# A change to a kernel

A Trainium2 kernel in raw Bass. Each change is traced through the code before it is run; then its result is given, and at the end why.

## The inputs

From the reference program:

~~~python
kernel_name = 'mk_recurrent_d1_jaxref_r8_88a42d'
~~~

The reference program's inputs, by name, type and shape:

~~~text
L0_attn_hidden_states: float32 [8, 512, 256]
L0_attn_Wq: float32 [256, 32, 64]
L0_attn_bq: float32 [32, 64]
L0_attn_Wk: float32 [256, 8, 64]
L0_attn_bk: float32 [8, 64]
L0_attn_Wv: float32 [256, 8, 64]
L0_attn_bv: float32 [8, 64]
L0_attn_Wo: float32 [32, 64, 256]
L0_attn_bo: float32 [256]
L0_attn_sinks: float32 [32]
L0_ffn_weight: float32 [256, 256]
L0_ffn_weight_scale: float32 []
L0_ffn_bias: float32 [256]
~~~

## The kernel

This version passes the check below. Parts that the changes do not touch are left out, as marked.

~~~python
from contextlib import ExitStack
import numpy as np
import concourse.bass as bass
import concourse.mybir as mybir
F32 = mybir.dt.float32
F32R = mybir.dt.float32r
BF16 = mybir.dt.bfloat16
U32 = mybir.dt.uint32
ALU = mybir.AluOpType
ACT = mybir.ActivationFunctionType
AX = mybir.AxisListType
P = 128
BATCH, SEQ, M = 8, 512, 256
HEADS, KV, D = 32, 8, 64
GROUP = HEADS // KV
TILES = SEQ // P
KT = M // P
QW = GROUP * D
ROT = QW + D
PW = ROT + D
HW = 2 * D
NR = 2 * GROUP
QKW = GROUP * HW + 3 * D
DV = D + 1
WINDOW = 128
WAVELENGTH = 150000.0
SCALE = D ** -0.25
LN_EPS = 1e-5
FP8_MAX, SCALE_EPS = 448.0, 1e-7
MASKED = -1e30
LOWEST = -3e38
EXPONENT_BITS = 0x7F800000
FP8_MIN_NORMAL = 2.0 ** -6
ROUND_TO_4_BITS = 1.5 * 2.0 ** 20
NP = 6
SIGMOID_LOWEST = -87.0
CHUNK = 1536
W_CHUNKS, O_CHUNKS = 2 * KT, 4
N_CHUNKS = W_CHUNKS + O_CHUNKS + 1
BLOCKS = [[k for k in (t - 1, t + 1, t) if 0 <= k < TILES] for t in range(TILES)]
FIRST = [sum(len(b) for b in BLOCKS[:t]) for t in range(TILES + 1)]
CUT = [sum(len(b) - 1 for b in BLOCKS[:t]) for t in range(TILES + 1)]
NB, NCUT = FIRST[-1], CUT[-1]
def at(eng, sem, per, step, k):
    if isinstance(step, int) and per * step + k <= 0:
        return
    eng.wait_ge(sem, step * per + k)
def stand_apart(eng, passed):
    eng.sem_inc(passed, 1)
def back(step, q, n):
    return (step, q - n) if q >= n else (step - 1, q - n + TILES)
def of_group(tensor, group, width):
    return tensor[:, group * width:(group + 1) * width] if isinstance(group, int) else \
        tensor[:, bass.ds(group * width, width)]
def filling(k, q):
    return (k + 2) * TILES + q if k is not None and k < 0 else None
# ... lines 57 to 69 left out
def gated_window_attention(nc, x, w_qkv, b_qkv, w_o, b_o, sinks, w_ffn, w_scale, b_ffn, rope_cos, rope_sin, out):
    x_t = x.rearrange("b (t p) m -> b p t m", p=P)
    out_t = out.rearrange("b (t p) m -> b p t m", p=P)
    with ExitStack() as ctx:
        def sb(name, shape, dt):
            return ctx.enter_context(nc.sbuf_tensor(name, shape, dt))
# ... lines 76 to 117 left out
        v = sb("v", [P, 2, TILES, DV], F32)
        qT_full = sb("qT_full", [P, TILES, GROUP * P], F32R)
        qT_high = sb("qT_high", [P, TILES, GROUP * P], F32R)
        neg_parts = sb("neg_parts", [P, TILES, NR], F32R)
        own_rows = sb("own_rows", [NR, GROUP], F32)
        kT_high = sb("kT_high", [P, 2, SEQ], F32R)
        kT_low = sb("kT_low", [P, 2, SEQ], F32R)
        junk = sb("junk", [P, 2, 3 * P], BF16)
# ... lines 126 to 136 left out
        def bank(name):
            return ctx.enter_context(nc.psum_tensor(name, [P, 512], F32))
        ring = [bank(f"ring{i}") for i in range(3)]
        score = [bank(f"score{i}") for i in range(2)]
        pv_bank = bank("pv_bank")
        acc = [bank(f"acc{i}") for i in range(2)]
        pv = pv_bank[:, 0:GROUP * DV].rearrange("p (h d) -> p h d", h=GROUP)
        def sem(name):
            return ctx.enter_context(nc.semaphore(name))
# ... lines 146 to 196 left out
        s_qfull_pe = sem("qfull_pe")
        s_qfull_done = sem("qfull_done")
        s_kT_pe = sem("kT_pe")
        s_kT_done = sem("kT_done")
        s_max_turned_pe = sem("max_turned_pe")
        s_qhigh_done = sem("qhigh_done")
        s_max_rows_done = sem("max_rows_done")
        s_max_pe = sem("max_pe")
        s_max_done = sem("max_done")
        s_small_self = sem("small_self")
        s_mh_done = sem("mh_done")
# ... lines 208 to 222 left out
        stage_in = [ctx.enter_context(nc.semaphore(f"stage_in{j}")) for j in range(2)]
# ... lines 224 to 235 left out
        FFN_CHUNK = W_CHUNKS
        def staged(n):
            width = chunks[n][1].shape[-1]
            return stage[:, (n % 2) * CHUNK:(n % 2) * CHUNK + width]
        @block.sync
        def _(sp):
            def load_x(n):
                if n >= 2:
                    sp.wait_ge(s_ln_done, n - 1)
                buf, got = (x_in, s_x_got) if n % 2 == 0 else (gate, s_x_odd_got)
                sp.dma_start(buf[:, :, :], x_t[n % BATCH]).then_inc(got, 16)
            def load_chunk(n):
                if n >= 2:
                    sp.wait_ge(s_w_lo_done, n - 1)
                sp.dma_start(staged(n), chunks[n][0]).then_inc(stage_in[n % 2], 16)
# ... lines 251 to 267 left out
            def result(n, j, x_b, out_b):
                sp.dma_start(x_res[:, :, :], x_b[:, 2 * j:2 * j + 2, :]).then_inc(s_res_got, 16)
                sp.wait_ge(s_fin_done, n * 2 + (j + 1))
                if out_b is not None:
                    sp.dma_start(out_b[:, 2 * j:2 * j + 2, :], x_res[:, :, :]).then_inc(s_out_put, 16)
                    sp.wait_ge(s_out_put, n * 32 + (16 * j - 16))
                    if not isinstance(n, int):
                        stand_apart(sp, s_sp_passed)
# ... lines 276 to 292 left out
        def _(pool):
# ... lines 294 to 317 left out
            def rstd_of(n):
                pool.wait_ge(s_ln_stat, n + 1)
                nc.gpsimd.tensor_tensor(var_eps[:, :], moments[:, :, 1], eps[:, :], ALU.add).then_inc(s_ln_eps, 1)
                pool.wait_ge(s_ln_eps, n + 1)
                nc.gpsimd.tensor_tensor(rstd[:, :], var_eps[:, :], minus_half[:, :], ALU.pow).then_inc(s_ln_rstd, 1)
# ... lines 323 to 340 left out
            def split_lo(a, q, par):
                at(pool, s_hi_done, 2 * TILES, a, 2 * q + 2)
                parts = qk_parts[:, par, q, 0:(GROUP + 1) * HW].rearrange("p (h w) -> p h w", w=HW)
                nc.gpsimd.tensor_tensor(parts[:, :, 0:D], turned[:, q % 2, :].rearrange("p (h d) -> p h d", d=D),
                                        parts[:, :, D:2 * D].bitcast(F32), ALU.subtract).then_inc(s_lo_done, 1)
            def finish(n, j):
                pool.wait_ge(s_gated, n * 2 + (j + 1))
                pool.wait_ge(s_res_got, n * 32 + (16 * j + 16))
                nc.gpsimd.tensor_tensor(x_res[:, :, :], x_res[:, :, :], gate[:, 2 * j:2 * j + 2, :], ALU.add) \
                    .then_inc(s_fin_done, 1)
            def cut(c, q):
                for n, k in enumerate(BLOCKS[q]):
                    if k == q:
                        continue
                    at(pool, s_exp_done, NB, c + 1, FIRST[q] + n + 1)
                    sign = 1 if k > q else -1
                    pr = prob[:, q % 2 * 3 + n, :].rearrange("p (h n) -> p h n", h=GROUP)
                    stand_apart(pool, s_pool_passed)
                    nc.gpsimd.affine_select(out=pr, in_=pr, compare_op=ALU.is_ge, fill=0.0, base=0,
                                            pattern=[[0, GROUP], [sign, P]], channel_multiplier=-sign) \
                        .then_inc(s_cut_done, 1)
            def step(it, par, groups, n=None, k=None, half=None):
                for q in range(TILES):
                    if groups[2] is not None:
                        cut(it, q)
                    fill = filling(k, q)
                    if fill is not None and fill + 2 <= BATCH:
                        rstd_of(fill + 2)
                    if (k, q) == (0, 2):
                        rstd_of(n + (BATCH + 1))
                    if (k, q) in ((0, 1), (0, 3)):
                        finish(n, q // 2)
                    if q >= 1 or groups[1] is not None:
                        split_lo(*back(it + 2, q, 1), par if q >= 1 else 1 - par)
                    turn(it + 2, q)
            rstd_of(0)
            rstd_of(1)
            run_steps(pool, step, first=lambda: None)
            finish(BATCH, 0)
            finish(BATCH, 1)
        @block.scalar
        def _(act):
            def chunk_high(n):
                act.wait_ge(stage_in[n % 2], 16 * (n // 2 + 1))
                if n == FFN_CHUNK:
                    act.wait_ge(s_const_in, 16 * len(consts))
                    nc.scalar.activation(staged(n), staged(n), ACT.Copy, scale=scale_w[:, 0:1]).then_inc(s_w_scaled, 1)
                    act.wait_ge(s_w_scaled, 1)
                nc.scalar.activation(chunks[n][1], staged(n), ACT.Copy).then_inc(s_w_hi_done, 1)
            act.wait_ge(s_id_ready, 4)
            nc.scalar.activation(ident_b[:, :], ident[:, :], ACT.Copy).then_inc(s_id_ready, 1)
            nc.scalar.activation(ident_r[:, :], ident[:, :], ACT.Copy).then_inc(s_id_ready, 1)
            act.sem_inc(s_exp_done, NB)
            def x_high(n, k):
                act.wait_ge(s_xT_pe, n * KT + (k + 1))
                nc.scalar.activation(xT_hi[:, k, :], ring[2 - k][:, :], ACT.Copy).then_inc(s_xT_hi_done, 1)
            def xq_turned(n, k):
                act.wait_ge(s_xqT_pe, n * KT + (k + 1))
                nc.scalar.activation(xqT[:, k, :], ring[2][:, :], ACT.Copy).then_inc(s_xqT_done, 1)
            def scale_x(n):
                act.wait_ge(s_xn_done, n + (BATCH + 1))
                nc.scalar.activation(x_in[:, :, :], xn[:, :, :], ACT.Copy, scale=inv_scale[:, 0:1]) \
                    .then_inc(s_x_scaled, 1)
            def ffn_exp(b, j):
                act.wait_ge(s_ffn_clamped, b * 2 + j + 1)
                nc.scalar.activation(ffn_e[:, :, :], ffn_e[:, :, :], ACT.Exp, scale=-1.0) \
                    .then_inc(s_ffn_exp, 1)
            def exps(c, q, n):
                at(act, s_score_pe, NB, c, FIRST[q] + n + 1)
                nc.scalar.activation(prob[:, q % 2 * 3 + n, :], score[(FIRST[q] + n) % 2][:, :], ACT.Exp) \
                    .then_inc(s_exp_done, 1)
            def q_full(b, q):
                at(act, s_qfull_pe, TILES, b, q + 1)
                nc.scalar.activation(qT_full[:, q, :], ring[0][:, :], ACT.Copy).then_inc(s_qfull_done, 1)
            def q_high(b, q):
                at(act, s_qfull_done, TILES, b, q + 1)
                nc.scalar.activation(qT_high[0:D, q, :], qT_full[D:2 * D, q, :].bitcast(F32), ACT.Copy) \
                    .then_inc(s_qhigh_done, 1)
            def k_turned(b, par, low):
                at(act, s_kT_pe, 2, b, 1 + low)
                if low:
                    nc.scalar.activation(kT_low[0:D, par, :], ring[2][0:D, :], ACT.Copy).then_inc(s_kT_done, 1)
                else:
                    nc.scalar.activation(kT_high[:, par, :], ring[2][:, :], ACT.Copy).then_inc(s_kT_done, 1)
            def max_rows(b, q, par):
                at(act, s_max_turned_pe, TILES, b, q + 1)
                for h in range(GROUP):
                    last = nc.scalar.activation(qT_high[D:D + NR, q, h * P:(h + 1) * P], ring[2][0:NR, 0:P],
                                                ACT.Copy, scale=own_rows[:, h:h + 1])
                last.then_inc(s_max_rows_done, 1)
                nc.scalar.activation(sink_exp[:, par, q, :], sink_arg[:, q, :], ACT.Exp).then_inc(s_sink_done, 1)
            def split_hi(a, q, par):
                at(act, s_turned_done, TILES, a, q + 1)
                parts = qk_parts[:, par, q, 0:(GROUP + 1) * HW].rearrange("p (h w) -> p h w", w=HW)
                nc.scalar.activation(parts[:, :, D:2 * D], turned[:, q % 2, :].rearrange("p (h d) -> p h d", d=D),
                                     ACT.Copy).then_inc(s_hi_done, 1)
                nc.scalar.activation(qk_parts[:, par, q, QKW - D:QKW], turned[:, q % 2, QW:ROT], ACT.Copy) \
                    .then_inc(s_hi_done, 1)
            def v_aside(a, q):
                at(act, s_v_ready, 1, a, 0)
                nc.scalar.activation(v_new[:, q, :], proj[:, q % 2, ROT:PW], ACT.Copy).then_inc(s_v_new_done, 1)
            def keep_v(b, par):
                at(act, s_v_new_done, TILES, b, TILES)
                at(act, s_pv_pe, TILES, b - 1, TILES)
                nc.scalar.activation(v[:, par, :, 0:D], v_new[:, :, :], ACT.Copy).then_inc(s_v_ready, 1)
            def o_high(c, q):
                at(act, s_oT_pe, TILES, c + 1, q + 1)
                nc.scalar.activation(oT_hi[:, q % 2, :], ring[2][:, 0:KT * P], ACT.Copy).then_inc(s_oT_hi_done, 1)
            def step(it, par, groups, n=None, k=None, half=None):
                _, b, c, _ = groups
                for q in range(TILES):
                    b1 = (b if q >= 1 else c) is not None
                    b2 = (b if q >= 2 else c) is not None
                    if c is not None:
                        exps(it, q, 0)
                    if b is not None and q == 1:
                        k_turned(it + 1, 1 - par, 0)
                        q_full(it + 1, 0)
                    if c is not None:
                        exps(it, q, 1)
                    if k == KV - 1 and q >= 2:
                        xq_turned(n + 1, q - 2)
                    if b1 and q != 1:
                        q_full(*back(it + 1, q, 1))
                    if (k, q) == (KV - 2, 0):
                        x_high(n + 1, 0)
                        x_high(n + 1, 1)
                    if b is not None and q == 1:
                        k_turned(it + 1, 1 - par, 1)
                    if q >= 1 or b is not None:
                        a_step, a_tile = back(it + 2, q, 1)
                        a_par = par if q >= 1 else 1 - par
                        split_hi(a_step, a_tile, a_par)
                        if q == 1 and b is not None:
                            keep_v(it + 1, 1 - par)
                        v_aside(a_step, a_tile)
                    if b2:
                        max_rows(*back(it + 1, q, 2), 1 - par if q >= 2 else par)
                    if c is not None and len(BLOCKS[q]) > 2:
                        exps(it, q, 2)
                    if c is not None and q != 1:
                        o_high(*back(it, q, 2))
                    if b1:
                        q_high(*back(it + 1, q, 1))
                    if c is not None and q == 1:
                        o_high(*back(it, q, 2))
                    fill = filling(k, q)
                    if fill is not None and W_CHUNKS + fill < N_CHUNKS:
                        chunk_high(W_CHUNKS + fill)
                    if (k, q) == (2, 0):
                        ffn_exp(n, half)
                    if (k, q) == (KV - 2, 0):
                        scale_x(n + 1)
            chunk_high(0)
            chunk_high(1)
            for k in range(KT):
                x_high(0, k)
            for n in range(2, W_CHUNKS):
                chunk_high(n)
            def first():
                act.wait_ge(s_inv_ready, 1)
                scale_x(0)
                for k in range(KT):
                    xq_turned(0, k)
            run_steps(act, step, first)
            for q in range(2):
                o_high(*back(BATCH * KV, q, 2))
        @block.vector
        def _(dve):
            def statistics(n, buf, tiles):
                for t in tiles:
                    nc.vector.bn_stats(stats[:, t, :], buf[:, t, :]).then_inc(s_ln_bn, 1)
            def moments_of(n):
                at(dve, s_xn_done, 1, n, 0)
                for t in range(TILES):
                    at(dve, s_ln_bn, TILES, n, t + 1)
                    stand_apart(dve, s_dve_passed)
                    last = nc.vector.bn_aggr(moments[:, t, :], stats[:, t, :])
                last.then_inc(s_ln_stat, 1)
            def normalise(n, buf, tiles):
                at(dve, s_ln_rstd, 1, n, 1)
                at(dve, s_xqT_pe, KT, n - (BATCH + 1), KT)
                for t in tiles:
                    last = nc.vector.tensor_scalar(xn[:, t, :], buf[:, t, :], moments[:, t, 0:1], rstd[:, t:t + 1],
                                                   ALU.subtract, ALU.mult)
                if TILES - 1 in tiles:
                    last.then_inc(s_xn_done, 1)
            def measure(n):
                dve.wait_ge(s_xn_done, n + 1)
                nc.vector.tensor_reduce(absmax[:, n:n + 1], xn[:, :, :], AX.XY, ALU.max,
                                        apply_absolute_value=True).then_inc(s_ln_done, 1)
            def chunk_low(n):
                dve.wait_ge(s_w_hi_done, n + 1)
                _, hi, lo = chunks[n]
                nc.vector.tensor_tensor(lo, staged(n), hi.bitcast(F32), ALU.subtract).then_inc(s_w_lo_done, 1)
            def exponents(n, j):
                at(dve, s_x_scaled, 1, n, 1)
                if j:
                    at(dve, s_xq_done, 2, n, 1)
                val, big = x_in[:, 2 * j:2 * j + 2, :], ffn_e[:, :, :]
                nc.vector.tensor_scalar(big.bitcast(U32), val.bitcast(U32), EXPONENT_BITS, None,
                                        ALU.bitwise_and).then_inc(s_quant_self, 1)
                at(dve, s_quant_self, 6, n, 3 * j + 1)
                nc.vector.tensor_scalar(big, big, FP8_MIN_NORMAL, ROUND_TO_4_BITS, ALU.max, ALU.mult) \
                    .then_inc(s_quant_self, 1)
            def quantise(n, j):
                val, big = x_in[:, 2 * j:2 * j + 2, :], ffn_e[:, :, :]
                at(dve, s_quant_self, 6, n, 3 * j + 2)
                nc.vector.tensor_tensor(val, val, big, ALU.add).then_inc(s_quant_self, 1)
                at(dve, s_quant_self, 6, n, 3 * j + 3)
                nc.vector.tensor_tensor(xq[:, 2 * j:2 * j + 2, :], val, big, ALU.subtract).then_inc(s_xq_done, 1)
            def x_low(n, k):
                at(dve, s_xT_hi_done, KT, n, k + 1)
                nc.vector.tensor_tensor(xT_lo[:, k, :], ring[2 - k][:, :], xT_hi[:, k, :].bitcast(F32),
                                        ALU.subtract).then_inc(s_xT_lo_done, 1)
            def ffn_bias_on(b, j):
                dve.wait_ge(s_fin_done, b * 2 + (j + 1))
                dve.wait_ge(s_ffn_pe, b * 2 + (j + 1))
                nc.vector.tensor_tensor(gate[:, 2 * j:2 * j + 2, :],
                                        ring[2][:, :].rearrange("p (t m) -> p t m", t=2),
                                        ffn_bias[:, :].rearrange("p (a m) -> p a m", a=1)
                                        .broadcast_to([P, 2, M]), ALU.add).then_inc(s_ffn_z, 1)
            def ffn_clamp(b, j):
                dve.wait_ge(s_ffn_z, b * 2 + 2)
                dve.wait_ge(s_xq_done, b * 2 + 2)
                dve.wait_ge(s_gate_done, b * 2 + j + 2)
                nc.vector.tensor_scalar(ffn_e[:, :, :], gate[:, bass.ds(j * 2, 2), :], SIGMOID_LOWEST, None,
                                        ALU.max).then_inc(s_ffn_clamped, 1)
            def ffn_one_more(b, j):
                dve.wait_ge(s_ffn_exp, b * 2 + j + 1)
                nc.vector.tensor_scalar(ffn_e[:, :, :], ffn_e[:, :, :], 1.0, None, ALU.add).then_inc(s_ffn_sum, 1)
            def ffn_invert(b, j, part):
                if part == 0:
                    dve.wait_ge(s_ffn_sum, b * 2 + j + 1)
                e = ffn_e[:, part // 2, part % 2 * P:(part % 2 + 1) * P]
                nc.vector.reciprocal(e, e).then_inc(s_ffn_inverse, 1)
            def ffn_gate(b, j):
                dve.wait_ge(s_ffn_inverse, b * 8 + j * 4 + 4)
                pair = gate[:, bass.ds(j * 2, 2), :]
                nc.vector.tensor_tensor(pair, pair, ffn_e[:, :, :], ALU.mult).then_inc(s_gate_done, 1)
            def gated(n, j):
                if j == 0:
                    dve.wait_ge(s_gate_done, n * 2 + 2)
                dve.wait_ge(s_wo_pe, n * (TILES * KV) + (2 + 2 * j))
                pair = gate[:, 2 * j:2 * j + 2, :]
                sums = ffn_e[:, :, :]
                nc.vector.tensor_tensor(sums, acc[j][:, :].rearrange("p (t m) -> p t m", t=2),
                                        out_bias[:, :].rearrange("p (a m) -> p a m", a=1).broadcast_to([P, 2, M]),
                                        ALU.add).then_inc(s_fin_read, 1)
                dve.wait_ge(s_fin_read, n * 2 + j + 1)
                nc.vector.tensor_tensor(pair, sums, pair, ALU.mult).then_inc(s_gated, 1)
            def projected(a, g, q):
                at(dve, s_proj_pe, TILES, a, q + 1)
                at(dve, s_turned_done, TILES, a, q - 1)
                at(dve, s_v_new_done, TILES, a, q - 1)
                nc.vector.tensor_tensor(proj[:, q % 2, :], ring[1][:, 0:PW], of_group(bias, g, PW), ALU.add) \
                    .then_inc(s_proj_done, 1)
            def maximum(b, q, h):
                if h == 0:
                    at(dve, s_neg_done, TILES, b, q)
                at(dve, s_max_pe, TILES * GROUP, b, GROUP * q + h + 1)
                k0 = max(q - 1, 0)
                cols = (min(q + 1, TILES - 1) - k0 + 1) * P
                m0 = (k0 - q + 1) * P
                stand_apart(dve, s_dve_passed)
                nc.vector.tensor_tensor_reduce(junk[:, h % 2, 0:cols], ring[h % 2][:, 0:cols], mask[:, m0:m0 + cols],
                                               1.0, LOWEST, ALU.add, ALU.max, row_max[:, h:h + 1]) \
                    .then_inc(s_max_done, 1)
            def negated(b, g, q):
                at(dve, s_max_done, TILES * GROUP, b, GROUP * (q + 1))
                at(dve, s_sink_done, TILES, b, q + 1)
                n_s = of_group(neg_sink, g, GROUP)
# ... lines 613 to 621 left out
            def normalised(c, q, par):
                at(dve, s_sink_done, TILES, c + 1, q + 1)
                at(dve, s_pv_pe, TILES, c + 1, q + 1)
                nc.vector.tensor_tensor(den[:, :], pv[:, :, D], sink_exp[:, par, q, :], ALU.add) \
                    .then_inc(s_norm_self, 1)
                at(dve, s_norm_self, 2 * TILES, c + 1, 2 * q + 1)
                nc.vector.reciprocal(rden[:, :], den[:, :]).then_inc(s_norm_self, 1)
                at(dve, s_norm_self, 2 * TILES, c + 1, 2 * q + 2)
                nc.vector.tensor_tensor(o_norm[:, :, :], pv[:, :, 0:D],
                                        rden[:, :].rearrange("p (h a) -> p h a", a=1).broadcast_to([P, GROUP, D]),
                                        ALU.mult).then_inc(s_norm_done, 1)
            def o_low(c, q):
                at(dve, s_oT_hi_done, TILES, c + 1, q + 1)
                nc.vector.tensor_tensor(oT_lo[:, q % 2, :], ring[2][:, 0:KT * P], oT_hi[:, q % 2, :].bitcast(F32),
                                        ALU.subtract).then_inc(s_oT_lo_done, 1)
            def largest():
                dve.wait_ge(s_ln_done, BATCH)
                nc.vector.tensor_reduce(amax[:, :], absmax[:, :], AX.X, ALU.max).then_inc(s_amax_done, 1)
                dve.wait_ge(s_amax_pe, 1)
                nc.vector.tensor_reduce(scale_row[:, 0:1], ring[0][0:1, 0:P], AX.X, ALU.max).then_inc(s_amax_self, 1)
                dve.wait_ge(s_amax_self, 1)
                nc.vector.tensor_scalar(scale_row[:, 1:2], scale_row[:, 0:1], 1.0 / FP8_MAX, SCALE_EPS, ALU.mult,
                                        ALU.max).then_inc(s_amax_self, 1)
                dve.wait_ge(s_amax_self, 2)
                nc.vector.reciprocal(scale_row[:, 2:3], scale_row[:, 1:2]).then_inc(s_amax_self, 1)
                dve.wait_ge(s_scale_pe, 1)
                nc.vector.tensor_copy(inv_scale[:, :], ring[1][:, 0:1]).then_inc(s_inv_ready, 1)
            def beside(n, k, q, half):
                fill = filling(k, q)
                if fill is not None:
# ... lines 652 to 659 left out
                    else:
                        largest()
                elif (k, q) == (0, 0):
                    dve.wait_ge(s_x_got, n * 16 + 16 * (BATCH // 2 + 2))
                    statistics(n + (BATCH + 1), x_in, (0, 1))
                elif (k, q) == (0, 1):
                    gated(n, 0)
                elif (k, q) == (0, 2):
                    statistics(n + (BATCH + 1), x_in, (2, 3))
                    moments_of(n + (BATCH + 1))
                elif (k, q) == (0, 3):
                    gated(n, 1)
                elif (k, q) == (1, 0):
                    normalise(n + (BATCH + 1), x_in, (0, 1))
                elif (k, q) == (1, 1):
                    normalise(n + (BATCH + 1), x_in, (2, 3))
                elif (k, q) == (1, 2):
                    ffn_bias_on(n, 0)
                elif (k, q) == (1, 3):
                    ffn_bias_on(n, 1)
                elif (k, q) == (KV - 2, 0):
                    x_low(n + 1, 0)
                    x_low(n + 1, 1)
                elif (k, q) == (2, 0):
                    ffn_clamp(n, half)
                elif (k, q) == (2, 2):
                    ffn_one_more(n, half)
                elif k in (2, 3) and 3 <= (k - 2) * TILES + q <= 6:
                    ffn_invert(n, half, (k - 2) * TILES + q - 3)
                elif (k, q) == (3, 3):
                    ffn_gate(n, half)
                elif (k, q) in ((KV - 2, 2), (KV - 1, 0)):
                    exponents(n + 1, k - (KV - 2))
                elif (k, q) in ((KV - 2, 3), (KV - 1, 1)):
                    quantise(n + 1, k - (KV - 2))
            def step(it, par, groups, n=None, k=None, half=None):
                a, b, c, _ = groups
                for q in range(TILES):
                    b_group = b if q >= 1 else c
                    beside(n, k, q, half)
                    projected(it + 2, a, q)
                    b_step, b_tile = back(it + 1, q, 1)
                    for h in range(GROUP):
                        if c is not None and h == GROUP - 1 and q != 1:
                            o_low(*back(it, q, 2))
                        if b_group is not None:
                            maximum(b_step, b_tile, h)
                    if b_group is not None:
                        negated(b_step, b_group, b_tile)
                    if c is not None and q == 1:
                        o_low(*back(it, q, 2))
                    if c is not None:
                        normalised(*back(it, q, 1), par if q >= 1 else 1 - par)
                    fill = filling(k, q)
                    if fill is not None and fill + 2 <= BATCH:
# ... lines 715 to 740 left out
            def first():
                for j in range(2):
                    exponents(0, j)
                    quantise(0, j)
                dve.wait_ge(s_bias_in, 16)
            run_steps(dve, step, first)
            o_low(*back(BATCH * KV, 0, 2))
            normalised(BATCH * KV - 1, TILES - 1, (BATCH * KV - 1) % 2)
            gated(BATCH, 0)
            o_low(*back(BATCH * KV, 1, 2))
            gated(BATCH, 1)
        @block.tensor
        def _(pe):
            def ring2_read(it, q):
                at(pe, s_oT_lo_done, TILES, it + 1, q - 2)
            def turn_x(n, k):
                for t in range(TILES):
                    last = nc.tensor.transpose(ring[2 - k][:, t * P:(t + 1) * P], xn[:, t, k * P:(k + 1) * P],
                                               ident[:, :])
                last.then_inc(s_xT_pe, 1)
            def turn_xq(n, k):
                for t in range(TILES):
                    last = nc.tensor.matmul(ring[2][:, t * P:(t + 1) * P], xq[:, t, k * P:(k + 1) * P],
                                            ident_b[:, :], start=True, stop=True)
                last.then_inc(s_xqT_pe, 1)
            def ffn(b, j):
                pe.wait_ge(s_xqT_done, b * KT + KT)
                for t in range(2):
                    tile = 2 * j + t
                    for k in range(KT):
                        for part in (ffn_hi, ffn_lo):
                            last = nc.tensor.matmul(ring[2][:, t * M:(t + 1) * M], xqT[:, k, tile * P:(tile + 1) * P],
                                                    part[:, k * M:(k + 1) * M], start=(k == 0 and part is ffn_hi),
                                                    stop=(k == KT - 1 and part is ffn_lo))
                last.then_inc(s_ffn_pe, 1)
            def project(a, g, q):
                products = [(left, right, k) for k in range(KT)
                            for left, right in ((xT_hi, w_hi), (xT_hi, w_lo), (xT_lo, w_hi))]
                for n, (left, right, k) in enumerate(products):
                    last = nc.tensor.matmul(ring[1][:, 0:PW], left[:, k, q * P:(q + 1) * P],
                                            of_group(right[:, k, :], g, PW), start=(n == 0),
                                            stop=(n == len(products) - 1))
                last.then_inc(s_proj_pe, 1)
            def turn_q_full(b, q, par):
                at(pe, s_lo_done, TILES, b, q + 1)
                at(pe, s_max_done, TILES * GROUP, b, GROUP * q - 1)
                for h in range(GROUP):
                    last = nc.tensor.matmul(ring[0][:, h * P:(h + 1) * P], qk_parts[:, par, q, h * HW:h * HW + 2 * D],
                                            ident_r[:, :], start=True, stop=True)
                last.then_inc(s_qfull_pe, 1)
            def turn_k(b, par, low):
                at(pe, s_lo_done, TILES, b, TILES)
                k0 = GROUP * HW
                if low:
                    at(pe, s_kT_done, 2, b, 1)
                for t in range(TILES):
                    src = qk_parts[:, par, t, k0:k0 + D] if low else qk_parts[:, par, t, k0 + D:k0 + 3 * D]
                    last = nc.tensor.matmul(ring[2][0:(D if low else 2 * D), t * P:(t + 1) * P], src,
                                            ident_r[:, :], start=True, stop=True)
                last.then_inc(s_kT_pe, 1)
            def turn_max(b, q):
                at(pe, s_neg_done, TILES, b, q + 1)
                nc.tensor.matmul(ring[2][0:NR, 0:P], neg_parts[:, q, :], ident_r[:, :], start=True, stop=True) \
                    .then_inc(s_max_turned_pe, 1)
            def score_rows(b, q, h, par, it, now):
                if h == 0:
                    at(pe, s_qfull_done, TILES, b, q + 1)
                elif h == 1:
                    at(pe, s_proj_done, TILES, it + 2, now + 1)
                else:
                    at(pe, s_max_done, TILES * GROUP, b, GROUP * q + h - 1)
                if q == 0 and h == 0:
                    at(pe, s_kT_done, 2, b, 1)
                k0 = max(q - 1, 0)
                cols = (min(q + 1, TILES - 1) - k0 + 1) * P
                nc.tensor.matmul(ring[h % 2][:, 0:cols], qT_full[:, q, h * P:(h + 1) * P],
                                 kT_high[:, par, k0 * P:k0 * P + cols], start=True, stop=True).then_inc(s_max_pe, 1)
            def scores(c, q, n, par):
                k, blk = BLOCKS[q][n], FIRST[q] + n
                if n == 0:
                    at(pe, s_qhigh_done, TILES, c, q + 1)
                    at(pe, s_max_rows_done, TILES, c, q + 1)
                    if q == 0:
                        at(pe, s_kT_done, 2, c, 2)
                at(pe, s_exp_done, NB, c + 1, blk - 1)
                nc.tensor.matmul(score[blk % 2][:, :], kT_high[:, par, k * P:(k + 1) * P], qT_full[:, q, :],
                                 start=True, stop=False)
                nc.tensor.matmul(score[blk % 2][:, :], kT_low[0:D + NR, par, k * P:(k + 1) * P],
                                 qT_high[0:D + NR, q, :], start=False, stop=True).then_inc(s_score_pe, 1)
            def weigh(c, q, h, par):
                if h == 0:
                    if q == 0:
                        at(pe, s_v_ready, 1, c, 1)
                    at(pe, s_exp_done, NB, c + 1, FIRST[q + 1])
                    at(pe, s_cut_done, NCUT, c + 1, CUT[q + 1])
                    at(pe, s_norm_done, TILES, c + 1, q)
                for n, k in enumerate(BLOCKS[q]):
                    last = nc.tensor.matmul(pv[:, h, :], prob[:, q % 2 * 3 + n, h * P:(h + 1) * P],
                                            v[:, par, k, :], start=(n == 0), stop=(n == len(BLOCKS[q]) - 1))
                if h == GROUP - 1:
                    last.then_inc(s_pv_pe, 1)
            def turn_o(c, q):
                at(pe, s_norm_done, TILES, c + 1, q + 1)
                o_flat = o_norm[:, :, :].rearrange("p h d -> p (h d)")
                for k in range(KT):
                    last = nc.tensor.transpose(ring[2][:, k * P:(k + 1) * P], o_flat[:, k * P:(k + 1) * P],
                                               ident[:, :])
                last.then_inc(s_oT_pe, 1)
            def out_project(c, g, q, fresh=False):
                at(pe, s_oT_lo_done, TILES, c + 1, q + 1)
                for k in range(KT):
                    for left, right in ((oT_hi, wo_hi), (oT_hi, wo_lo), (oT_lo, wo_hi)):
                        w_g = right[:, (g * KT + k) * M:(g * KT + k + 1) * M] if isinstance(g, int) else \
                            right[:, bass.ds(g * (KT * M) + k * M, M)]
                        last = nc.tensor.matmul(acc[q // 2][:, (q % 2) * M:(q % 2 + 1) * M],
                                                left[:, q % 2, k * P:(k + 1) * P], w_g,
                                                start=fresh and k == 0 and left is oT_hi and right is wo_hi, stop=True,
                                                skip_group_check=True)
                last.then_inc(s_wo_pe, 1)
            def largest():
                pe.wait_ge(s_amax_done, 1)
                pe.wait_ge(s_max_done, TILES * GROUP - 2 * GROUP)
                nc.tensor.transpose(ring[0][0:1, 0:P], amax[:, :], ident[:, :]).then_inc(s_amax_pe, 1)
                pe.wait_ge(s_amax_self, 3)
                nc.tensor.matmul(ring[1][:, 0:1], ones[:, :], scale_row[:, 2:3], start=True, stop=True) \
                    .then_inc(s_scale_pe, 1)
            def beside(n, k, q):
                if filling(k, q) == BATCH - 1:
                    largest()
                elif k == 1 and q >= 2:
                    ring2_read(n * KV + k, q)
                    ffn(n, q - 2)
                elif (k, q) == (KV - 2, 0):
                    pe.wait_ge(s_xn_done, n + (BATCH + 2))
                    ring2_read(n * KV + k, q)
                    turn_x(n + 1, 0)
                    at(pe, s_max_done, TILES * GROUP, n * KV + k, TILES * GROUP - GROUP)
                    turn_x(n + 1, 1)
                elif k == KV - 1 and q >= 2:
                    pe.wait_ge(s_xq_done, n * 2 + 4)
                    ring2_read(n * KV + k, q)
                    turn_xq(n + 1, q - 2)
            def step(it, par, groups, n=None, k=None, half=None):
                a, b, c, before = groups
                with_c = c is not None
                for q in range(TILES):
                    with_b1 = (b if q >= 1 else c) is not None
                    with_b2 = (b if q >= 2 else c) is not None
                    b1, b1_par = back(it + 1, q, 1), 1 - par if q >= 1 else par
                    b2 = back(it + 1, q, 2)
                    c1, c1_par = back(it, q, 1), par if q >= 1 else 1 - par
                    new_x = (k, q) == (KV - 2, 0)
                    def projection():
                        if new_x:
                            pe.wait_ge(s_xT_lo_done, n * KT + 2 * KT)
                        at(pe, s_max_done, TILES * GROUP, it + 1, GROUP * (q - 1))
                        project(it + 2, a, q)
                    if with_c:
                        scores(it, q, 0, par)
                    if q == 1 and b is not None:
                        ring2_read(it, q)
                        turn_k(it + 1, 1 - par, False)
                    if with_c:
                        scores(it, q, 1, par)
                    if not new_x:
                        beside(n, k, q)
                    if filling(k, q) == BATCH - 1:
                        pe.wait_ge(s_inv_ready, 1)
                    if with_b1:
                        turn_q_full(*b1, b1_par)
                    if new_x:
                        beside(n, k, q)
                    if not with_c:
                        at(pe, s_proj_done, TILES, it + 2, q)
                    if not new_x:
                        projection()
                    if q == 1 and b is not None:
                        turn_k(it + 1, 1 - par, True)
                    if with_c and len(BLOCKS[q]) > 2:
                        scores(it, q, 2, par)
                    def maxima_turn():
                        if new_x:
                            pe.wait_ge(s_xT_lo_done, n * KT + (KT + 1))
                        elif k == 1 and q >= 2:
                            pe.wait_ge(s_ffn_z, n * 2 + (q - 1))
                        elif k == KV - 1 and q >= 2:
                            pe.wait_ge(s_xqT_done, n * KT + (KT + q - 1))
                        elif q == 1:
                            at(pe, s_kT_done, 2, it + 1, 2)
                        else:
                            ring2_read(it, q)
                            if not with_c or q == 0:
                                at(pe, s_max_rows_done, TILES, it + 1, q - 2)
                        if with_b2:
                            turn_max(*b2)
                    def row(h):
                        if with_b1:
                            score_rows(*b1, h, b1_par, it, q)
                    def weighed(h):
                        if with_c:
                            weigh(*c1, h, c1_par)
                    def heads_turn():
                        if with_c:
                            at(pe, s_max_rows_done, TILES, it + 1, q - 1)
                            turn_o(*back(it, q, 2))
                    def outwards():
                        if with_c:
                            c3, c3_tile = back(it, q, 3)
                            fresh = (k, q) in ((0, 3), (1, 1))
                            if (k, q) in ((0, 3), (1, 1)):
                                pe.wait_ge(s_fin_read, n * 2 + 1 + k)
                            out_project(c3, c if q == 3 else before, c3_tile, fresh)
                    if new_x:
                        row(0)
                        weighed(0)
                        weighed(1)
                        maxima_turn()
                        projection()
                        weighed(2)
                        weighed(3)
                        row(1)
                        heads_turn()
                        row(2)
                        outwards()
                        row(3)
                    elif q == 0:
                        maxima_turn()
                        row(0)
                        weighed(0)
                        weighed(1)
                        row(1)
                        weighed(2)
                        row(2)
                        heads_turn()
                        weighed(3)
                        row(3)
                        outwards()
                    elif q == 1:
                        row(0)
                        weighed(0)
                        weighed(1)
                        maxima_turn()
                        row(1)
                        weighed(2)
                        row(2)
                        weighed(3)
                        row(3)
                        outwards()
                        heads_turn()
                    else:
                        maxima_turn()
                        row(0)
                        weighed(0)
                        row(1)
                        weighed(1)
                        heads_turn()
                        row(2)
                        weighed(2)
                        row(3)
                        weighed(3)
                        outwards()
            pe.wait_ge(s_id_ready, 6)
            pe.wait_ge(s_ones_ready, 2)
            pe.wait_ge(s_xn_done, 1)
            turn_x(0, 0)
            turn_x(0, 1)
            pe.wait_ge(s_const_in, 16 * len(consts))
            for j in range(2):
                nc.tensor.matmul(acc[j][:, :], ones[:, :], bias[0:1, 0:2 * M], start=True, stop=True,
                                 skip_group_check=True)
            pe.wait_ge(s_xT_lo_done, KT)
            pe.wait_ge(s_w_lo_done, W_CHUNKS)
            pe.sem_inc(s_pv_pe, TILES - 1)
            pe.sem_inc(s_oT_pe, TILES - 2)
            pe.sem_inc(s_wo_pe, TILES - 3)
            def first():
                pe.wait_ge(s_xq_done, 2)
                pe.wait_ge(s_max_rows_done, 2)
                turn_xq(0, 0)
                pe.wait_ge(s_xqT_done, 1)
                turn_xq(0, 1)
                pe.wait_ge(s_xqT_done, KT)
                pe.wait_ge(s_w_lo_done, N_CHUNKS)
            run_steps(pe, step, first)
            END = BATCH * KV
            for h in range(GROUP):
                weigh(END - 1, TILES - 1, h, (END - 1) % 2)
            ring2_read(END, 0)
            turn_o(END - 1, TILES - 2)
            out_project(END - 1, KV - 1, TILES - 3)
            ring2_read(END, 1)
            turn_o(END - 1, TILES - 1)
            out_project(END - 1, KV - 1, TILES - 2)
            out_project(END - 1, KV - 1, TILES - 1)
def kernel(L0_attn_hidden_states, L0_attn_Wq, L0_attn_bq, L0_attn_Wk, L0_attn_bk, L0_attn_Wv, L0_attn_bv, L0_attn_Wo,
           L0_attn_bo, L0_attn_sinks, L0_ffn_weight, L0_ffn_weight_scale, L0_ffn_bias):
    import concourse.bacc as bacc
    from concourse.bass_utils import run_bass_kernel_spmd
    def host(a):
        return np.asarray(a)
    wq = host(L0_attn_Wq).reshape(KT, P, KV, QW)
    wk = host(L0_attn_Wk).reshape(KT, P, KV, D)
    wv = host(L0_attn_Wv).reshape(KT, P, KV, D)
    w_qkv = np.concatenate([wq, wk, wv], axis=3).reshape(KT, P, KV * PW)
    b_qkv = np.concatenate([host(L0_attn_bq).reshape(KV, QW), host(L0_attn_bk), host(L0_attn_bv)], axis=1).reshape(-1)
    w_o = host(L0_attn_Wo).reshape(KV * KT, P, M).transpose(1, 0, 2).reshape(P, KV * KT * M)
    w_ffn = host(L0_ffn_weight).T.reshape(KT, P, M).transpose(1, 0, 2).reshape(P, KT * M)
    inv_freq = np.float32(1.0) / np.float32(WAVELENGTH) ** (np.arange(D // 2, dtype=np.float32) * np.float32(2.0) / D)
    freqs = np.arange(SEQ, dtype=np.float32)[:, None] * inv_freq.astype(np.float32)[None, :]
    c, sn = np.cos(freqs) * np.float32(SCALE), np.sin(freqs) * np.float32(SCALE)
    cos = np.repeat(c, 2, axis=1).reshape(TILES, P, D).transpose(1, 0, 2)
    sin = np.stack([-sn, sn], axis=-1).reshape(TILES, P, D).transpose(1, 0, 2)
    arrays = {"x": host(L0_attn_hidden_states), "w_qkv": w_qkv, "b_qkv": b_qkv, "w_o": w_o, "b_o": host(L0_attn_bo),
              "sinks": host(L0_attn_sinks), "w_ffn": w_ffn, "w_scale": host(L0_ffn_weight_scale).reshape(1),
              "b_ffn": host(L0_ffn_bias), "rope_cos": cos.astype(np.float32), "rope_sin": sin.astype(np.float32)}
    arrays = {f"in_{n}": np.ascontiguousarray(a) for n, a in arrays.items()}
    nc = bacc.Bacc("TRN2", target_bir_lowering=False, num_devices=1)
    args = [nc.dram_tensor(n, a.shape, mybir.dt.from_np(a.dtype), kind="ExternalInput").ap()
            for n, a in arrays.items()]
    out = nc.dram_tensor("out", (BATCH, SEQ, M), F32, kind="ExternalOutput").ap()
# ... lines 1061 to 1064 left out
~~~

## The check

Each version is built for the chip and then run in the instruction-level simulator with its race detector on. The run must end, and the outputs must be finite and agree with the reference within bounds. A version can fail by a data race, a semaphore race, a deadlock, NaN or inf, wrong values, a read of memory that it has not written, or a refusal by the build. The simulator fills memory that was never written with NaN and refuses most reads of bytes that still belong to an earlier tile. The race detector takes semaphore waits and drains, with what follows from them, as order. Queue order serves between TensorE's matmuls and transposes, except in the row-tile case below; on another engine it does not order a compute instruction's write after an earlier compute instruction's read, whatever the distance. It also counts as data races, when nothing orders them, two engines on one PSUM bank and 32-partition quadrant, reads included; two matmuls from different row tiles of one tiling mode into one bank and quadrant; and two Pool instructions in which different Q7 cores both read or both write the same 16 partitions, the cores being counted from each operand's start partition. A wait on an engine's compute instruction covers its earlier compute instructions. Most reads of SBUF or PSUM bytes last written under another tensor's name are refused, padding included.

## Change 1, to the kernel above

~~~diff
--- before.py
+++ after.py
@@ -412,7 +412,6 @@
             def q_full(b, q):
                 at(act, s_qfull_pe, TILES, b, q + 1)
                 nc.scalar.activation(qT_full[:, q, :], ring[0][:, :], ACT.Copy).then_inc(s_qfull_done, 1)
-            def q_high(b, q):
                 at(act, s_qfull_done, TILES, b, q + 1)
                 nc.scalar.activation(qT_high[0:D, q, :], qT_full[D:2 * D, q, :].bitcast(F32), ACT.Copy) \
                     .then_inc(s_qhigh_done, 1)
@@ -480,8 +479,6 @@
                         exps(it, q, 2)
                     if c is not None and q != 1:
                         o_high(*back(it, q, 2))
-                    if b1:
-                        q_high(*back(it + 1, q, 1))
                     if c is not None and q == 1:
                         o_high(*back(it, q, 2))
                     fill = filling(k, q)
@@ -804,17 +801,19 @@
                     .then_inc(s_max_turned_pe, 1)
             def score_rows(b, q, h, par, it, now):
                 if h == 0:
-                    at(pe, s_qfull_done, TILES, b, q + 1)
-                elif h == 1:
+                    at(pe, s_qhigh_done, TILES, b, q + 1)
                     at(pe, s_proj_done, TILES, it + 2, now + 1)
                 else:
-                    at(pe, s_max_done, TILES * GROUP, b, GROUP * q + h - 1)
+                    at(pe, s_max_done, TILES * GROUP, b, GROUP * q + h)
                 if q == 0 and h == 0:
                     at(pe, s_kT_done, 2, b, 1)
                 k0 = max(q - 1, 0)
                 cols = (min(q + 1, TILES - 1) - k0 + 1) * P
-                nc.tensor.matmul(ring[h % 2][:, 0:cols], qT_full[:, q, h * P:(h + 1) * P],
-                                 kT_high[:, par, k0 * P:k0 * P + cols], start=True, stop=True).then_inc(s_max_pe, 1)
+                nc.tensor.matmul(ring[0][:, 0:cols], qT_high[0:D, q, h * P:(h + 1) * P],
+                                 kT_high[0:D, par, k0 * P:k0 * P + cols], start=True, stop=True).then_inc(s_max_pe, 1)
+                nc.tensor.matmul(ring[1][:, 0:cols], qT_full[D:2 * D, q, (h + 1) * P:(h + 2) * P],
+                                 kT_high[D:2 * D, par, k0 * P:k0 * P + cols], start=True, stop=True) \
+                    .then_inc(s_max_pe, 1)
             def scores(c, q, n, par):
                 k, blk = BLOCKS[q][n], FIRST[q] + n
                 if n == 0:
@@ -958,45 +957,37 @@
                         projection()
                         weighed(2)
                         weighed(3)
-                        row(1)
                         heads_turn()
                         row(2)
                         outwards()
-                        row(3)
                     elif q == 0:
                         maxima_turn()
                         row(0)
                         weighed(0)
                         weighed(1)
-                        row(1)
                         weighed(2)
                         row(2)
                         heads_turn()
                         weighed(3)
-                        row(3)
                         outwards()
                     elif q == 1:
                         row(0)
                         weighed(0)
                         weighed(1)
                         maxima_turn()
-                        row(1)
                         weighed(2)
                         row(2)
                         weighed(3)
-                        row(3)
                         outwards()
                         heads_turn()
                     else:
                         maxima_turn()
                         row(0)
                         weighed(0)
-                        row(1)
                         weighed(1)
                         heads_turn()
                         row(2)
                         weighed(2)
-                        row(3)
                         weighed(3)
                         outwards()
             pe.wait_ge(s_id_ready, 6)
~~~

### Trace

1. Hunks in diff order.
 - ACT `q_full`: the body of `q_high` is joined on, so one call writes `qT_full[:, q]`, then `qT_high[0:D, q]`; it touches s_qfull_pe, s_qfull_done and s_qhigh_done.
 - ACT `step`: the later `q_high(*back(it + 1, q, 1))` call is gone.
 - PE `score_rows`: head 0 waits on s_qhigh_done and s_proj_done; any other head waits on s_max_done at `GROUP * q + h`. Each call issues two 64-row matmuls, one to ring[0] and one to ring[1], with two s_max_pe increments.
 - PE `step`: `row(1)` and `row(3)` leave all four branches.

2. ACT coverage. The old `q_high` ran when `b1` held. `q_full` runs for `b1 and q != 1`, and for `b is not None and q == 1`. At q = 1, `b1` equals `b is not None`, so the same set of tiles is covered. Inside the joined body, `at(act, s_qfull_done, TILES, b, q + 1)` awaits the increment of the activation just before it, so the read of `qT_full` is ordered and the wait can be met.

3. Does the earlier write to `qT_high[0:D, q]` overtake a reader? At q = 1 the write is `q_full(it + 1, 0)`. The old tile 0 is read by `scores(it, 0, ·)`. ACT has already done `exps(it, 1, 0)`, which waits s_score_pe at `FIRST[1] + 1` = 3, past both blocks of tile 0. At q = 2 the write is tile 1, after `exps(it, 2, 0)`, whose wait at FIRST[2] + 1 = 6 passes tile 1's three blocks. At q = 0 the write is tile 3 of step `it`, after a wait on the first block of `it`, which covers all of `it - 1`. The new readers, `score_rows` of the previous step, come on PE before those scores, and a wait on an engine's compute instruction covers its earlier compute instructions. No race here.

4. What do the new operands hold? `turn_q_full` transposes `[lo, hi]`, so `qT_full[D:2 * D]` is the high part, and ACT copies it to `qT_high[0:D]`. `turn_k` high uses `k0 + D:k0 + 3 * D`, which is hi twice: `split_hi` writes one copy in the head block and another at `QKW - D`. Both halves of `kT_high` are therefore K high. Each new product is q_hi · k_hi, where the old one was (q_lo + q_hi) · k_hi. The value serves as the maximum that is subtracted, and `sink_arg` and the score rows appear to take it from the same place. The lines inside `negated` that would prove this are left out. A slightly different shift should cancel in the quotient.

5. Legality. The first matmul has both operands at partition 0 with 64 rows, the second both at partition 64. The Trainium skill's TensorE page places row tiles by the operands' start partition, with 0/32/64/96 allowed. The outputs are `cols` = 256 or 384 fp32 in one bank, and both cover partitions 0-127 from start 0. The head slices for h = 0 are 0:128 and 128:256; for h = 2 they are 256:384 and 384:512, inside GROUP * P = 512. The two row tiles write different banks, so they do not collide.

6. Count of s_max_pe. Two calls by two increments give 4 per tile, as before. Head 0 raises it to 4q + 1 on ring[0] and head 1 to 4q + 2 on ring[1]; DVE `maximum` waits for `GROUP * q + h + 1` and reads `ring[h % 2]`. These two increments now come from different row tiles, which raises a question: can the wait for 4q + 1 be met by the second matmul? The skill's TensorE page says concurrent matmuls complete in program order. The check excepts row tiles from queue order only where they write one bank and quadrant, which these two do not; a small doubt about a semaphore race remains.

7. Bank reuse inside a tile. h = 2 waits s_max_done at 4q + 2, meaning heads 0 and 1 are both read, before both banks are rewritten. `turn_q_full` of tile q waits 4q - 1 = 4(q - 1) + 3, the read of head 2 in ring[0]. `projection` at q waits 4(q - 1), all heads of the tile two back, which covers ring[1] where `projection()` precedes `row(0)`. In `score_rows` h = 0, s_qhigh_done covers ACT's read of ring[0], and s_proj_done covers DVE's read of ring[1].

8. That last wait formerly stood at h = 1: `at(pe, s_proj_done, TILES, it + 2, now + 1)`. It needs DVE `projected` for tile `now` of step `it + 2`, which itself waits `at(dve, s_proj_pe, TILES, a, q + 1)`. PE must therefore already have issued `project(it + 2, a, now)`. Branch by branch:
 - Ordinary q = 0, 1, 2, 3: `if not new_x: projection()` runs before the branch, so `row(0)` can be met. Example it = 0, q = 1: the wait is for 4·2 + 2 = 10, and the projection of that tile is PE's tenth, already issued.
 - Filling steps: projection also precedes; the added wait `it + 2, q` before it is for the previous tile.
 - `new_x`, that is (k, q) = (KV - 2, 0) = (6, 0): the early `projection()` is skipped. The branch reads `row(0)`, `weighed(0)`, `weighed(1)`, `maxima_turn()`, `projection()`.

9. Following (6, 0) in the first batch element, it = 6. `with_b1` is `c is not None`, true in a main step. `row(0)` calls `score_rows(6, 3, 0, ...)` with now = 0. Its wait is s_proj_done ≥ 4·8 + 0 + 1 = 33. Up to then PE has issued `project` for steps 0 to 7, which is 32 tiles. The 33rd comes from the `projection()` four calls later on the same PE queue. DVE in step 6, q = 0 stands at `projected(8, a, 0)`, waiting s_proj_pe ≥ 33, so s_proj_done stays at 32.

10. Could another increment lift s_proj_done to 33? Among the printed lines only `projected` increments it, one per tile. The printed presets are s_exp_done, s_pv_pe, s_oT_pe and s_wo_pe. An extra one on s_proj_done would also weaken the DVE-read guard on ring[1], and nothing printed shows it. `run_steps` is left out, but the `new_x` branch is reached for any main sequence running k through 6, and `turn_x(n + 1, ...)` depends on it.

11. Before the change, `row(0)` there used only ring[0] and waited s_qfull_done; `row(1)`, with the proj wait, followed `projection()`. The pairing moved the ring[1] wait to head 0 in every branch, yet this branch keeps its old order. PE stops at `row(0)`, then DVE stops at `projected`, and ACT starves once its next PE product is missing. The cycle is PE → s_proj_done → DVE → s_proj_pe → PE.

12. Weighing. The circular wait at (6, 0) is certain on every schedule. The only earlier candidate is the doubt of step 6 over row-tile increments, and the in-order completion of matmuls speaks against it. Data orders where `projection()` precedes `row(0)`, operand contents and shapes closed, apart from the unseen part of `negated`. The forecast is a hang in the first pass through k = KV - 2, q = 0.

Verdict before the run: it deadlocks (chance of passing: 3 in 100).

### Result

The version deadlocked.

~~~text
DeadlockException: Deadlock detected!
simulate(): machine quiescent with 15 timeline(s) still parked — deadlock:
  Core 0: PE waits for DVE, DVE waits for PE.
  The program has branches, so an instruction said to be still to come may never run.
  Core 0: PE is stuck at I-5601 (Matmult, kernel.py:812): proj_done (Sem144) is 32 and must be >= 33. DVE I-2369 (TensorTensor, kernel.py:593) adds 1 on each pass of its loop, and DVE is stuck in that loop at I-3396; 23 more instructions wou
~~~

## Trying a fix

Steps 8, 9 and 11 found this fault. PE, stuck at the first row matmul, needs proj_done (Sem144) 33 and sees 32; DVE's add, which the cut message names, needs the `projection()` queued behind `row(0)`. A repair must put `row(0)` after `projection()`; then the projection also cannot overwrite ring[1] scores.

~~~diff
--- before.py
+++ after.py
@@ -951,9 +951,9 @@
                             out_project(c3, c if q == 3 else before, c3_tile, fresh)
                     if new_x:
-                        row(0)
                         weighed(0)
                         weighed(1)
                         maxima_turn()
                         projection()
+                        row(0)
                         weighed(2)
                         weighed(3)
~~~

PE now issues projection 33 before it waits for its evacuation, so DVE can answer, and ring[1] passes from `turn_x` to projection to `row(0)` in turn. `heads_turn()` still precedes `row(2)`, so `o_low` before the last maximum is served. No count changes. The remaining risk is the unprinted part of `negated`. Chance of passing: 77 in 100.

The patched version passed the check.

The pass confirms that with `row(0)` behind `projection()` the wait for `s_proj_done` can be met; the patched version was not run on a chip. The patch cures the fault and keeps the pairing. In the `new_x` branch the ring[0] product of head 0 no longer goes ahead of the projection, as it did before the change. The "must" in the try was too strong: splitting the call, so that only the ring[1] matmul and its wait follow `projection()`, would also break this cycle (not run). The other three branches already issue the projection first, so no other printed place needs mending.

## Why change 1 failed

The deciding rule comes from the code: a wait cannot be met by an increment that depends on a later instruction of the waiting queue. Before the change, the `new_x` branch kept it by issuing `row(1)`, which carried the wait, after `projection()`. A chip would hang too (not run): the Trainium skill's page on debugging hangs names unsatisfiable semaphore waits as a cause.

The trace in hindsight. Steps 8 and 9 decided it, and they hold. Step 6 left a doubt about two increments of `s_max_pe` from different row tiles; the patched version keeps both, so the checker accepts them, and for a chip the TensorE page's in-order completion is what speaks for them. Step 4 rested partly on the left-out lines of `negated`; the patched version keeps the same high-part maxima, so its values are within the bounds. Step 10 leaned on printed increments only, and the reported count agrees with it.

To carry over. When a semaphore wait moves to an earlier place in a queue, check in every branch of the issuing order, the special one included, that whatever this same queue must issue for the awaited increment to happen is issued before the wait.
